# A change to a kernel

A Trainium2 kernel in raw Bass. Each change is traced through the code before it is run; then its result is given, and at the end why.

## The inputs

The reference program's inputs, by name, type and shape:

~~~text
x: float32 [16, 128, 256]
ctx_2048: float32 [16, 128, 256]
mask_BxS2_bf1: bool [16, 128]
mask_Bx1xSxS2_ff0: float32 [16, 1, 128, 128]
mask_BxS2_ik0: int32 [16, 128]
L0_xattn_ln1_w: float32 [256]
L0_xattn_ln1_b: float32 [256]
L0_xattn_q_w: float32 [256, 256]
L0_xattn_q_b: float32 [256]
L0_xattn_k_w: float32 [256, 256]
L0_xattn_k_b: float32 [256]
L0_xattn_v_w: float32 [256, 256]
L0_xattn_v_b: float32 [256]
L0_xattn_cproj_w: float32 [256, 256]
L0_xattn_cproj_b: float32 [256]
L0_xattn_ln2_w: float32 [256]
L0_xattn_ln2_b: float32 [256]
L0_xattn_fc_w: float32 [256, 1024]
L0_xattn_fc_b: float32 [1024]
L0_xattn_proj_w: float32 [1024, 256]
L0_xattn_proj_b: float32 [256]
L1_xattn_Wq: float32 [256, 256]
L1_xattn_bq: float32 [256]
L1_xattn_Wk: float32 [256, 64]
L1_xattn_bk: float32 [64]
L1_xattn_Wv: float32 [256, 64]
L1_xattn_bv: float32 [64]
L1_xattn_Wo: float32 [256, 256]
L1_xattn_bo: float32 [256]
L1_xattn_gamma: float32 [256]
L1_xattn_beta: float32 [256]
L2_xattn_q_w: float32 [256, 256]
L2_xattn_q_b: float32 [256]
L2_xattn_kv_w: float32 [256, 512]
L2_xattn_kv_b: float32 [512]
L2_xattn_out_w: float32 [256, 256]
L2_xattn_out_b: float32 [256]
L2_xattn_postnorm_w: float32 [256]
L2_xattn_mlp_w1: float32 [256, 1024]
L2_xattn_mlp_b1: float32 [1024]
L2_xattn_mlp_w2: float32 [1024, 256]
L2_xattn_mlp_b2: float32 [256]
L3_xattn_Wq: float32 [256, 256]
L3_xattn_Wk: float32 [256, 256]
L3_xattn_Wv: float32 [256, 256]
L3_xattn_Wo: float32 [256, 256]
L3_xattn_ln_gamma: float32 [256]
L3_xattn_ln_beta: float32 [256]
L3_xattn_gate: float32 [1]
~~~

## The kernel

This version passes the check below. Parts that the changes do not touch are left out, as marked.

~~~python
from contextlib import ExitStack
import numpy as np
import concourse.bass as bass
from concourse import mybir
B = 16
T = 128
D = 256
DT = D // 128
INNER = 4 * D
FT = INNER // 128
G = 2
GT = G * T
GROUPS = B // G
# ... lines 14 to 20 stand in the diff
    def __init__(self, name, heads, head, kv_heads, key_tiles, unit, scale, eps, ln_x=False, ln_c=False,
                 load_ct=False, store_ct=False, mlp=False, float_mask=False):
        self.name, self.heads, self.head, self.kv_heads = name, heads, head, kv_heads
        self.key_tiles, self.unit, self.scale, self.eps = key_tiles, unit, scale, eps
        self.ln_x, self.ln_c, self.load_ct, self.store_ct = ln_x, ln_c, load_ct, store_ct
        self.mlp, self.float_mask = mlp, float_mask
        self.group = heads // kv_heads
        self.kc = kv_heads * head
        self.k_rows, self.k_tiles = min(self.kc, 128), -(-self.kc // 128)
        self.units = [(b, h) for b in range(G) for h in range(0, heads, unit)]
        self.prefix = name + "_xattn_"
        self.place, first = {}, 0
# ... lines 33 to 42 left out
ITERS = GROUPS * len(LAYERS)
# ... lines 44 to 56 left out
def layer_of(i):
    return LAYERS[i // GROUPS]
# ... lines 59 to 119 left out
    total, done, at, low, placed = sum(c for _, c in work), 0.0, 0, {}, {}
# ... lines 121 to 127 left out
        at = min(max(at, want, low), places - 1)
# ... lines 129 to 132 left out
class Signal:
    def __init__(self, sem, step=1):
        self.sem, self.step, self.count, self.risen = sem, step, {}, set()
    def plan(self, keys):
        for key in keys:
            assert key not in self.count, key
            self.count[key] = len(self.count) + 1
    def rise(self, key):
        assert key in self.count and key not in self.risen, key
        self.risen.add(key)
        return self.sem, self.step
    def at(self, key):
        return self.step * self.count[key]
def xattn_program(nc, ins, out):
# ... lines 147 to 149 left out
    with ctx:
        def sb(name, shape, dt=F32):
            return ctx.enter_context(nc.sbuf_tensor(name, shape, dt))
# ... lines 153 to 155 left out
        def signal(name, step=1):
            signals.append(Signal(ctx.enter_context(nc.semaphore(name)), step))
            return signals[-1]
        def f32(ap):
            return ap.bitcast(F32)
# ... lines 161 to 165 left out
        w_big = [sb(f"w_big_{x}", [128, BIG_COLS], F32R) for x in ("hi", "lo")]
        w_small = [sb(f"w_small_{x}", [128, SMALL_COLS], F32R) for x in ("hi", "lo")]
        stacks = [sb(f"stacks{s}", [128, 48 * GT], BF16) for s in range(2)]
# ... lines 169 to 174 left out
        z_odd = sb("z_odd", [128, 512])
        x_tok = [sb(f"x_tok{s}", [128, G, D]) for s in range(2)]
        norm = sb("norm", [128, G, D])
        heads_out = [sb(f"heads_out{s}", [128, G, D]) for s in range(2)]
        x_hi, x_lo = (sb(f"x_{x}", [128, DT, GT], F32R) for x in ("hi", "lo"))
        c_hi, c_lo = (sb(f"c_{x}", [128, DT, GT], F32R) for x in ("hi", "lo"))
        p_hi, p_lo = (sb(f"p_{x}", [128, DT, GT], F32R) for x in ("hi", "lo"))
        hid_hi, hid_lo = (sb(f"hid_{x}", [128, FT, GT], F32R) for x in ("hi", "lo"))
        t32 = [sb(f"t32_{s}", [128, DT, GT]) for s in range(4)]
        parts = [sb(f"parts{s}", [128, 3, DT, GT], BF16) for s in range(2)]
        raw = [sb(f"raw{s}", [128, 512]) for s in range(2)]
# ... lines 186 to 192 stand in the diff
        variance = {f: sb(f"variance_{f}", [128, G]) for f in "xp"}
        rstd = {f: sb(f"rstd_{f}", [128, G]) for f in "xp"}
        minus_half = sb("minus_half", [128, G])
        spare = sb("spare", [128, 2])
# ... lines 197 to 203 stand in the diff
                     for x in ("v", "o", "gamma", "beta")})
        cols = {layer.name: sb(f"cols_{layer.name}", [128, 12 + FT]) for layer in LAYERS}
        Q_COL, K_COL, W1_COL, B1_COL, W2_COL, B2_COL, F_COL = 0, 2, 4, 6, 8, 10, 12
        gate = sb("gate", [128, 2 + B])
        key_ok = sb("key_ok", [B, 3])
        mask_f = heads_out[1][0:B, 0, 0:T]
        mask_i32 = heads_out[1][0:B, 0, T:2 * T].bitcast(mybir.dt.int32)
        mask_u8 = heads_out[1][0:B, 1, 0:T // 4].bitcast(mybir.dt.uint8)
        mask_b = heads_out[1][0:B, 1, 64:64 + T].bitcast(BF16).rearrange("p (m t) -> p m t", m=2)
        ps_a = [ctx.enter_context(nc.psum_tensor(f"ps_a{i}", [128, 512], F32)) for i in range(2)]
# ... lines 214 to 223 left out
        units = [(i, b, h0) for i in range(ITERS) for b, h0 in layer_of(i).units]
        N = len(units)
        first_unit = [units.index((i,) + layer_of(i).units[0]) for i in range(ITERS)]
        last_unit = [first_unit[i] + len(layer_of(i).units) - 1 for i in range(ITERS)]
        before = {i: [key for key, _ in side_work(i)] for i in (-2, -1)}
# ... lines 229 to 233 left out
        side = before[-2] + before[-1] + [key for n in range(N) for h in range(2) for key in beside[n, h]] + behind
# ... lines 235 to 238 left out
        projected = [key for key in side if key[0] in ("Q", "K")]
        temps = [key for key in side if key[0] in ("TX", "TC", "TO", "TL", "F", "Q", "K")]
        temp_of = {key: n for n, key in enumerate(temps)}
# ... lines 242 to 251 stand in the diff
        of_layer = {layer.name: [("W",) + c for c in CHUNKS[layer.name]] for layer in LAYERS}
        late_keys = [key for key in chunk_keys if key[1] != "L0"]
        def low_by_dve(key):
# ... lines 255 to 272 left out
            return g.sem, g.at(was)
        def att_bank(key):
            return ps_d[att_use_of[key] % 2]
# ... lines 276 to 284 stand in the diff
        const_loaded.plan(["u8", "i32", "gate"])
        bias_stored = signal("bias_stored", 16)
        bias_stored.plan(["bias", "ok"])
        factor_loaded = signal("factor_loaded", 16)
        factor_loaded.plan(["ok"])
# ... lines 290 to 315 left out
        bias_cleared = signal("bias_cleared")
# ... lines 317 to 329 left out
        mt_full, mt_out = signal("mt_full"), signal("mt_out")
# ... lines 331 to 334 left out
        s_full.plan([key for key in side if in_psum(key) and not (key[0] == "M" and key[2] == 0)])
# ... lines 336 to 343 left out
        w_lo.plan([key for key in chunk_keys if not low_by_dve(key)])
        w_lo_dve.plan([key for key in chunk_keys if low_by_dve(key) and key[1] != "L3"])
# ... lines 346 to 362 left out
        c_loaded.plan([i for i in range(ITERS) if not layer_of(i).load_ct])
        ct_loaded.plan([(i, x) for i in range(ITERS) if layer_of(i).load_ct for x in ("hi", "lo")])
        ct_stored.plan([(i, x) for i in range(ITERS) if layer_of(i).store_ct for x in ("hi", "lo")])
        residual_ready.plan([key[1] for key in side if key[0] == "RB"])
        mlp_bias_added.plan([key[1] for key in side if key[0] == "MB"])
# ... lines 368 to 388 left out
        def q_stack(i):
            layer = layer_of(i)
            return stacks[i % 2][:, 0:layer.heads * GT].rearrange("p (h t) -> p h t", t=GT)
        def k_stack(i):
            layer = layer_of(i)
            first, n = layer.heads, layer.key_tiles * layer.kv_heads
            return stacks[i % 2][:, first * GT:(first + n) * GT].rearrange("p (k h t) -> p k h t", k=layer.key_tiles,
                                                                           t=GT)
# ... lines 397 to 405 left out
        def stationary_values(i, block, h):
            layer = layer_of(i)
            first = (block * layer.kv_heads + h) * (layer.head + 1)
# ... lines 409 to 430 left out
        def homes(key, part):
# ... lines 432 to 438 left out
            to = weight(matrix, layer)[part][:, tile, :]
# ... lines 440 to 442 left out
        def turned_homes(key, part):
# ... lines 444 to 446 left out
            for into in range(DT):
                of = d[:, 128 * into:128 * into + 128]
                if matrix in ("q", "k"):
                    n = 128 // layer.head
                    to = by_dimension(weight(matrix, layer)[part][:, into, :], layer.heads)
# ... lines 452 to 484 left out
        for layer in LAYERS:
# ... lines 486 to 488 left out
        with nc.Block() as block:
            @block.sync
            def _(sp):
# ... lines 492 to 495 left out
                def load_chunk(key):
                    _, name, matrix, tile, c0, width = key
                    n = late_keys.index(key)
                    sp.wait_ge(*low_made(late_keys[n - 2] if n >= 2 else of_layer["L0"][15 + 2 * n]))
                    sp.dma_start(staged(key), ins[name + "_xattn_" + MATRICES[name][matrix]][
                        128 * tile:128 * tile + 128, c0:c0 + width]).then_inc(*raw_loaded[n % 2].rise(key))
                def write_parts(key):
                    i, layer, s = key[1], layer_of(key[1]), key[1] % 2
                    of = parts[projected.index(key) % 2]
                    sp.wait_ge(parts_ready.sem, parts_ready.at(key))
                    if key[0] == "Q":
                        if i >= 2:
                            sp.wait_ge(q_stacked[s].sem, q_stacked[s].at((i - 2, 2)))
# ... lines 509 to 511 left out
                    k, rows_n, n = key[2], layer.k_rows, 3 * layer.k_tiles
                    if i >= 2:
                        sp.wait_ge(k_stacked[s].sem, k_stacked[s].at(last_key_load(i - 2)))
                    sp.dma_start(k_dram[s][k][0:n * rows_n * GT].rearrange("(n r k) -> r n k", r=rows_n, k=GT),
                                 of[:].rearrange("r p t k -> r (p t) k") if layer.k_tiles == DT else
                                 of[0:rows_n, :, 0, :]).then_inc(*k_written[s][k].rise(i))
                def stack_queries(i):
                    layer, s = layer_of(i), i % 2
                    if i >= 2:
                        sp.wait_ge(b_full.sem, b_full.at((last_unit[i - 2], 1)))
                    sp.wait_ge(q_written[s].sem, q_written[s].at(i))
                    part = layer.head * layer.heads * GT
                    for n, (p0, slot, count) in enumerate(Q_SLOTS):
                        sp.dma_start(q_stack(i)[slot * layer.head:(slot + count) * layer.head, :, :],
                                     q_dram[s][p0 * part:(p0 + count) * part].rearrange(
                                         "(r h k) -> r h k", h=layer.heads, k=GT)).then_inc(*q_stacked[s].rise((i, n)))
                def stack_keys(i):
                    layer, s, g = layer_of(i), i % 2, i % GROUPS
                    part = layer.head * layer.kv_heads * GT
                    for k in range(layer.key_tiles):
                        sp.wait_ge(k_written[s][k].sem, k_written[s][k].at(i))
                        for n, (p0, slot, count) in enumerate(K_SLOTS):
                            sp.dma_start(k_stack(i)[slot * layer.head:(slot + count) * layer.head, k, :, :],
                                         k_dram[s][k][p0 * part:(p0 + count) * part].rearrange(
                                             "(r h k) -> r h k", h=layer.kv_heads, k=GT)).then_inc(
                                *k_stacked[s].rise((i, k, n)))
                    if not layer.float_mask:
                        if i == 0:
                            sp.wait_ge(bias_stored.sem, bias_stored.at("ok"))
                        row = bias_dram[1 if layer.key_tiles == 2 else 0, g * GT:(g + 1) * GT]
                        sp.dma_start(k_stack(i)[PR:PR + 1, 0, :, :], row.rearrange(
                            "(o h t) -> o h t", o=1, h=1).broadcast_to([1, layer.kv_heads, GT])).then_inc(
                            *k_stacked[s].rise((i, "bias")))
                def store_ct(i):
                    if layer_of(i).store_ct:
                        sp.wait_ge(lo_ready.sem, lo_ready.at(("TC", i)))
                        for n, (x, t) in enumerate((("hi", c_hi), ("lo", c_lo))):
                            sp.dma_start(ct_dram[i, n, :, :], f32(flat(t[:]))).then_inc(*ct_stored.rise((i, x)))
                def store_y(i):
                    layer = layer_of(i)
                    if layer.float_mask:
                        sp.wait_ge(y_scaled.sem, y_scaled.at(i))
                    else:
                        key = ("M", i, 0) if layer.mlp else ("O", i)
                        g = s_out[use_of[key] % 2]
                        sp.wait_ge(g.sem, g.at(key))
                    of = norm if layer.float_mask else x_tok[i % 2]
                    sp.dma_start(tokens(x_dram[i // GROUPS + 1], i), of[:]).then_inc(*y_stored[i % 2].rise(i))
                early = of_layer["L0"]
                sp.dma_start(x_in[:], tokens(x_dram[0], 0)).then_inc(*x_loaded.rise(0))
                for key in early[0:4]:
                    load_first(key)
                sp.dma_start(c_tok[:], tokens(ins["ctx_2048"], 0)).then_inc(*c_loaded.rise(0))
                sp.dma_start(mask_u8, ins["mask_BxS2_bf1"]).then_inc(*const_loaded.rise("u8"))
                sp.dma_start(mask_i32, ins["mask_BxS2_ik0"]).then_inc(*const_loaded.rise("i32"))
                sp.dma_start(gate[:, 0:1], ins["L3_xattn_gate"].partition_broadcast(128)).then_inc(
# ... lines 568 to 572 left out
                sp.wait_ge(const_ready.sem, const_ready.at("ok"))
                sp.dma_start(bias_dram.rearrange("m (b t) -> b m t", b=B), mask_b).then_inc(*bias_stored.rise("bias"))
                sp.dma_start(ok_dram.unsqueeze(1), key_ok[:, 0:1]).then_inc(*bias_stored.rise("ok"))
# ... lines 576 to 578 left out
                sp.dma_start(gate[:, 2:2 + B], ok_dram.partition_broadcast(128)).then_inc(*factor_loaded.rise("ok"))
# ... lines 580 to 582 left out
                for i in range(ITERS + 1):
# ... lines 584 to 597 left out
                    for key in of_layer["L0"][14:] if i == 0 else ():
                        n = of_layer["L0"].index(key) - 12
                        sp.wait_ge(*low_made(of_layer["L0"][8 + n // 2 - 1 if n < 6 else 13]))
# ... lines 601 to 604 left out
                for s in range(2):
                    sp.wait_ge(y_stored[s].sem, y_stored[s].at(ITERS - 2 + s))
            @block.tensor
            def _(pe):
# ... lines 609 to 627 left out
                def transposed_projection(key, matrix, source, tiles, rows_n):
                    d = take(key)
                    hi, lo = weight(matrix, layer_of(key[1]))
                    for t in range(tiles):
                        cut = slice(rows_n * t, rows_n * t + rows_n)
# ... lines 633 to 636 left out
                def projection(key, matrix, source, width):
                    d = take(key)
                    hi, lo = weight(matrix, layer_of(key[1]))
                    for b in range(G):
                        cut = slice(b * T, b * T + T)
# ... lines 642 to 646 left out
                def inputs_ready(i, of_x):
# ... lines 648 to 650 left out
                    elif layer.load_ct:
                        pe.wait_ge(ct_loaded.sem, ct_loaded.at((i, "lo")))
                    else:
                        pe.wait_ge(lo_ready.sem, lo_ready.at(("TC", i)))
                def side_step(key):
# ... lines 656 to 703 left out
                    elif kind == "F":
# ... lines 705 to 710 left out
                        hi, lo = weight("f", layer_of(i))
                        for j in range(2):
                            cut = slice((2 * c + j) * 128, (2 * c + j) * 128 + 128)
# ... lines 714 to 717 left out
                    elif kind == "M":
# ... lines 719 to 723 left out
                        hi, lo = weight("m", layer_of(i))
                        cut = slice(b * T, b * T + T)
# ... lines 726 to 730 left out
                def att_take(key):
                    n = att_use_of[key]
                    if n >= 2:
                        kind, u = att_uses[n - 2]
                        g = {"MT": mt_out, "PV": pv_out, "OT": ot_out}[kind]
                        pe.wait_ge(g.sem, g.at(u))
                    return att_bank(key)
                def scores_for_maxima(n, f):
                    i, b, h0 = units[n]
                    layer, s, cut = layer_of(i), i % 2, slice(b * T, b * T + T)
                    U, KT = layer.unit, layer.key_tiles
                    if n == first_unit[i] and f == 0:
                        pe.wait_ge(q_stacked[s].sem, q_stacked[s].at((i, 2)))
                        pe.wait_ge(k_stacked[s].sem, k_stacked[s].at(last_key_load(i)))
# ... lines 745 to 759 stand in the diff
                    d = att_take(("MT", n))
                    nc.tensor.transpose(d[:, 0:64].bitcast(BF16), m_parts[:, n % 2, :], ident_b[:]).then_inc(
                        *mt_full.rise(n))
                def scores_less_maxima(n):
                    i, b, h0 = units[n]
                    layer, cut = layer_of(i), slice(b * T, b * T + T)
                    pe.wait_ge(mt_out.sem, mt_out.at(n))
                    for f in range(2):
                        if n >= 1:
                            pe.wait_ge(b_out.sem, b_out.at((n - 1, f)))
                        d = ps_b[f]
# ... lines 771 to 779 stand in the diff
                        if n >= 1:
                            pe.wait_ge(b_out.sem, b_out.at((n - 1, f)))
                        pe.wait_ge(z_less[f].sem, z_less[f].at(n))
                        for j in range(4):
                            last = nc.tensor.transpose(ps_b[f][:, j * T:(j + 1) * T],
                                                       z_half(n, f)[:, j * T:(j + 1) * T], ident[:])
                        last.then_inc(*b_full.rise((n, f)))
                def weighted_values(n):
                    i, b, h0 = units[n]
                    layer, KT = layer_of(i), layer_of(i).key_tiles
# ... lines 790 to 796 left out
                    for k in range(KT):
                        for u in range(layer.unit):
                            half, j = (k, u) if KT == 2 else (u // 4, u % 4)
                            e = probs[:, (2 * n + half) % 4, j * T:(j + 1) * T]
                            last = nc.tensor.matmul(
                                d[32 * (u % 4):32 * (u % 4) + 32, (u // 4) * T:(u // 4) * T + T],
                                stationary_values(i, b * KT + k, (h0 + u) // layer.group), e, start=k == 0,
                                stop=k == KT - 1)
                    last.then_inc(*pv_full.rise(n))
                def turn_outputs(n):
                    pe.wait_ge(pv_out.sem, pv_out.at(n))
                    d = att_take(("OT", n))
                    for j in range(layer_of(units[n][0]).unit // 4):
                        last = nc.tensor.transpose(d[:, j * T:(j + 1) * T], o_t[:, n % 2, j * T:(j + 1) * T], ident[:])
                    last.then_inc(*ot_full.rise(n))
                pe.wait_ge(eye_ready.sem, eye_ready.at("eye"))
                for key in before[-2] + before[-1]:
# ... lines 814 to 823 stand in the diff
                    if n < N:
                        for key in beside[n, 0]:
                            side_step(key)
                        if is_masked(n):
                            turn_scores(n)
                        else:
                            scores_less_maxima(n)
                    if n >= 2:
# ... lines 832 to 837 stand in the diff
                for key in behind:
                    side_step(key)
            @block.scalar
            def _(act):
# ... lines 842 to 846 left out
                def evacuate(key, layer, w_col=None, b_col=None):
                    to = temp(key)
# ... lines 849 to 851 left out
                    if w_col is None:
                        nc.scalar.activation(flat(to[:]), d[:], ACT.Copy).then_inc(*left(key))
# ... lines 854 to 861 left out
                def side_step(key):
# ... lines 863 to 897 left out
                    elif kind in ("Q", "K"):
# ... lines 899 to 906 left out
                        rows_n, tiles, col = (128, DT, Q_COL) if kind == "Q" else (layer.k_rows, layer.k_tiles, K_COL)
# ... lines 908 to 943 left out
                def load_ct(i):
                    if layer_of(i).load_ct:
                        g = i % GROUPS
                        act.wait_ge(s_full.sem, s_full.at(("V", i - 1, 0)))
                        act.wait_ge(ct_stored.sem, ct_stored.at((GROUPS - 1, "lo")))
# ... lines 949 to 967 left out
                def load_columns(layer):
                    g = cols_loaded[layer.name]
                    for n, (to, of) in enumerate(column_loads(layer)):
                        with nc.allow_non_contiguous_dma(reason="a few hundred elements, once in a layer"):
                            act.dma_start(to, of).then_inc(*g.rise(n))
                def maxima_less_scores(n):
                    act.wait_ge(a_out.sem, a_out.at((n, 1)))
                    for j in range(4):
# ... lines 976 to 981 stand in the diff
                act.wait_ge(eye_ready.sem, eye_ready.at("half"))
                nc.scalar.activation(act_spare[:, 1:2], minus_half[:, 0:1], ACT.Exp)
# ... lines 984 to 989 left out
                with nc.allow_non_contiguous_dma(reason="a few hundred elements, once"):
                    act.dma_start(v_bias_dram.unsqueeze(1), ins["L2_xattn_kv_b"].rearrange(
                        "(n e) -> n e", e=2)[:, 1:2]).then_inc(*v_bias_stored.rise("v"))
# ... lines 993 to 1007 stand in the diff
                        for f in range(2):
                            act.wait_ge(b_full.sem, b_full.at((n, f)))
                            nc.scalar.activation(probs[:, (2 * n + f) % 4, :], ps_b[f][:], ACT.Exp,
                                                 scale=-1.0 if is_masked(n) and f else 1.0).then_inc(
                                *b_out.rise((n, f)))
                        if n == first_unit[units[n][0]]:
                            if real(units[n][0] - 1):
                                load_residual(units[n][0] - 1)
                            if real(units[n][0] + 1):
                                load_mask(units[n][0] + 1)
                    if n:
                        act.wait_ge(pv_full.sem, pv_full.at(n - 1))
                        width = layer_of(units[n - 1][0]).unit * 32
                        nc.scalar.activation(o_t[:, (n - 1) % 2, 0:width], att_bank(("PV", n - 1))[:, 0:width],
# ... lines 1022 to 1027 stand in the diff
                load_residual(ITERS - 1)
                for key in behind:
                    side_step(key)
            @block.vector
            def _(dve):
# ... lines 1033 to 1037 left out
                def tick():
                    steps["n"] += 1
                    return step_sem, 1
                def here():
                    dve.wait_ge(step_sem, steps["n"])
                def norm_stats(f, i, source, eps, square):
                    for b in range(G):
                        nc.vector.bn_stats(out=stats[f][:, b, :], in_=source[:, b, :]).then_inc(*tick())
                    here()
                    for b in range(G):
                        nc.vector.bn_aggr(out=moments[f][:, b, :], in_=stats[f][:, b, :]).then_inc(*tick())
                    here()
                    if square:
                        nc.vector.tensor_tensor(out=variance[f][:], in0=moments[f][:, :, 0], in1=moments[f][:, :, 0],
                                                op=ALU.mult).then_inc(*tick())
                        here()
                        nc.vector.scalar_tensor_tensor(
                            out=variance[f][:], in0=moments[f][:, :, 1], scalar=eps, in1=variance[f][:], op0=ALU.add,
                            op1=ALU.add).then_inc(*spread_ready[f].rise(i))
                    else:
                        nc.vector.tensor_scalar(variance[f][:], moments[f][:, :, 1], eps, None, ALU.add).then_inc(
# ... lines 1059 to 1069 left out
                def high_half(key, hi):
                    g = s_out[use_of[key] % 2]
                    dve.wait_ge(g.sem, g.at(key))
                    nc.vector.tensor_copy(hi, temp(key)[:]).then_inc(*hi_ready.rise(key))
                def side_step(key):
                    kind, i = key[0], key[1]
                    if kind == "W" and key[1] == "L3":
                        scale = LAYERS[3].scale if key[2] == "q" else 1.0
                        dve.wait_ge(w_hi.sem, w_hi.at(key))
                        for n, ((of, lo), (_, hi)) in enumerate(zip(turned_homes(key, 1), turned_homes(key, 0))):
                            last = nc.vector.scalar_tensor_tensor(out=lo, in0=of, scalar=scale, in1=f32(hi),
                                                                  op0=ALU.mult, op1=ALU.subtract)
                            if n == 0:
                                last.then_inc(*tick())
# ... lines 1084 to 1102 left out
                    elif kind == "TC":
                        if layer_of(i).store_ct and i > 0:
                            dve.wait_ge(ct_stored.sem, ct_stored.at((i - 1, "lo")))
# ... lines 1106 to 1110 left out
                    elif kind in ("Q", "K"):
                        layer, n = layer_of(i), projected.index(key)
                        d = bank(key)
                        rows_n, tiles, col = (128, DT, Q_COL) if kind == "Q" else (layer.k_rows, layer.k_tiles, K_COL)
# ... lines 1115 to 1118 left out
                        for t in range(tiles):
# ... lines 1120 to 1128 left out
                            if t < tiles - 1:
                                last.then_inc(*tick())
# ... lines 1131 to 1134 left out
                        nc.vector.tensor_copy(parts[n % 2][0:rows_n, 1, 0:tiles, :], of[0:rows_n, 0:tiles, :]).then_inc(
                            *p1_ready.rise(key))
                    elif kind == "V":
# ... lines 1138 to 1140 left out
                        to = value_columns(i)
                        if i % GROUPS < 2 and layer.name != "L3" and k == 0:
                            nc.vector.memset(to[:, :, :, layer.head:layer.head + 1], 1.0).then_inc(*tick())
# ... lines 1144 to 1146 left out
                        for b in range(G):
# ... lines 1148 to 1154 left out
                            if b < G - 1:
                                last.then_inc(*tick())
# ... lines 1157 to 1162 left out
                    elif kind == "O":
                        layer, s = layer_of(i), i % 2
                        h = x_tok[s]
                        if layer.name == "L3":
                            dve.wait_ge(residual_loaded[s].sem, residual_loaded[s].at(i))
                            d = full(key)
                            for b in range(G):
# ... lines 1170 to 1173 left out
                                if b < G - 1:
                                    last.then_inc(*tick())
# ... lines 1176 to 1180 left out
                        nc.vector.tensor_tensor(out=flat(h[:]), in0=d[:], in1=flat(h[:]), op=ALU.add).then_inc(*left(key))
# ... lines 1182 to 1192 left out
                    elif kind == "M" and key[2] == 1:
# ... lines 1194 to 1196 left out
                        nc.vector.tensor_tensor(out=flat(h[:]), in0=d[:], in1=flat(h[:]), op=ALU.add).then_inc(*left(key))
                def maxima(n):
                    i, b, h0 = units[n]
                    layer = layer_of(i)
                    U, p = layer.unit, n % 2
                    if layer.float_mask:
# ... lines 1203 to 1206 left out
                        for f in range(2):
                            dve.wait_ge(a_full.sem, a_full.at((n, f)))
                            nc.vector.tensor_copy(spare[:, f:f + 1], minus_half[:, 0:1])
                            for j in range(4):
                                u = 4 * f + j
                                last = nc.vector.tensor_tensor_reduce(
                                    out=z_half(n, f)[:, j * T:(j + 1) * T], in0=ps_a[f][:, j * T:(j + 1) * T],
                                    in1=mask_tok[i % 2][:, b, :], scale=1.0, scalar=-LARGEST, op0=ALU.add,
                                    op1=ALU.max, accum_out=m_neg[:, p, u:u + 1])
                                if j < 3:
                                    last.then_inc(*tick())
                            last.then_inc(*a_out.rise((n, f)))
                        return
                    for f in range(2):
                        dve.wait_ge(a_full.sem, a_full.at((n, f)))
                        nc.vector.tensor_reduce(
                            out=m_neg[:, p, f * (U // 2):(f + 1) * (U // 2)],
# ... lines 1224 to 1232 stand in the diff
                    layer = layer_of(i)
                    U, HD = layer.unit, layer.head
                    if n == first_unit[i] and i >= 2:
                        dve.wait_ge(s_full.sem, s_full.at(("TO", i - 2)))
                    if n == first_unit[i] and i == 1:
                        dve.wait_ge(bias_stored.sem, bias_stored.at("ok"))
                    dve.wait_ge(ot_full.sem, ot_full.at(n))
                    d = att_bank(("OT", n))[:, 0:U * 32].rearrange("p (h e) -> p h e", e=32)
                    nc.vector.reciprocal(r_inv[:, n % 2, 0:U].unsqueeze(2), d[:, :, HD:HD + 1]).then_inc(*tick())
                    here()
                    nc.vector.tensor_tensor(
# ... lines 1244 to 1263 stand in the diff
                    nc.vector.tensor_reduce(out=key_ok[:, 1:2], in_=mask_f, axis=AX.X, op=ALU.add).then_inc(
                        *const_ready.rise("count"))
                    nc.vector.tensor_scalar(mask_b[:, 0, :], mask_f, 0.0, -BIG, ALU.is_equal, ALU.mult).then_inc(
                        *const_ready.rise("bias0"))
                    nc.vector.tensor_scalar(mask_b[:, 1, :], mask_i32, 0.0, -BIG, ALU.is_equal, ALU.mult).then_inc(
                        *const_ready.rise("bias1"))
                    dve.wait_ge(const_ready.sem, const_ready.at("bias1"))
                    nc.vector.reciprocal(key_ok[:, 2:3], key_ok[:, 1:2]).then_inc(*const_ready.rise("inverse"))
                    dve.wait_ge(const_ready.sem, const_ready.at("inverse"))
                    nc.vector.tensor_scalar(key_ok[:, 0:1], key_ok[:, 2:3], 0.0, 1.0, ALU.mult, ALU.add).then_inc(
# ... lines 1274 to 1279 left out
                def later_vectors():
                    scale_query_bias(LAYERS[1])
                    dve.wait_ge(factor_loaded.sem, factor_loaded.at("ok"))
                    dve.wait_ge(tanh_ready.sem, tanh_ready.at("gate"))
                    nc.vector.tensor_scalar(gate[:, 2:2 + B], gate[:, 2:2 + B], gate[:, 1:2], None,
                                            ALU.mult).then_inc(*const_ready.rise("factors"))
# ... lines 1286 to 1294 left out
                for n in range(N + 2):
                    if n == first_unit[1]:
                        later_vectors()
# ... lines 1298 to 1305 stand in the diff
                        maxima(n + 1)
                    for h in range(2):
                        if h == 1 and n >= 2:
                            divide(n - 2)
                        for key in beside[n, h] if n < N else ():
# ... lines 1311 to 1314 left out
            def _(pool):
# ... lines 1316 to 1319 left out
                def low_half(key, hi, lo):
                    pool.wait_ge(hi_ready.sem, hi_ready.at(key))
                    nc.gpsimd.tensor_tensor(out=lo, in0=temp(key)[:], in1=f32(hi), op=ALU.subtract).then_inc(
                        *lo_ready.rise(key))
                def side_step(key):
# ... lines 1325 to 1339 left out
                    elif kind == "F":
                        cut = slice(2 * key[2], 2 * key[2] + 2)
                        low_half(key, hid_hi[:, cut, :], hid_lo[:, cut, :])
                    elif kind in ("Q", "K"):
                        layer, n = layer_of(i), projected.index(key)
                        rows_n, tiles = (128, DT) if kind == "Q" else (layer.k_rows, layer.k_tiles)
# ... lines 1346 to 1350 left out
                    elif kind == "RB":
# ... lines 1352 to 1354 left out
                        to = x_tok[s]
                        if layer.name == "L2":
                            to = norm
# ... lines 1358 to 1362 left out
                        nc.gpsimd.tensor_tensor(out=to[:], in0=x_tok[s][:], in1=repeat(rows[layer.name, "o"][:], G),
                                                op=ALU.add).then_inc(*residual_ready.rise(i))
                    elif kind == "O" and layer_of(i).name != "L3":
                        power("p", i)
                    elif kind == "NP" and layer_of(i).float_mask:
# ... lines 1368 to 1371 left out
                        nc.gpsimd.tensor_tensor(out=norm[:], in0=norm[:], in1=repeat(rows["L1", "beta"][:], G),
                                                op=ALU.add).then_inc(*y_scaled.rise(i))
                    elif kind == "MB":
                        s = i % 2
                        pool.wait_ge(norm_ready["p"].sem, norm_ready["p"].at(i))
                        nc.gpsimd.tensor_tensor(out=x_tok[s][:], in0=x_tok[s][:],
                                                in1=repeat(rows[layer_of(i).name, "m"][:], G), op=ALU.add).then_inc(
                            *mlp_bias_added.rise(i))
                def scores_less_maxima(n):
                    pool.wait_ge(a_out.sem, a_out.at((n, 0)))
                    z = z_half(n, 0).rearrange("p (h k) -> p h k", h=4)
                    nc.gpsimd.tensor_tensor(out=z, in0=z, in1=m_neg[:, n % 2, 0:4].unsqueeze(2).broadcast_to(
                        [128, 4, T]), op=ALU.subtract).then_inc(*z_less[0].rise(n))
                nc.gpsimd.memset(ident[:], 0.0).then_inc(*eye_ready.rise("zero"))
# ... lines 1386 to 1416 left out
~~~

## The check

Each version is built for the chip and then run in the instruction-level simulator with its race detector on. The run must end, and the outputs must be finite and agree with the reference within bounds. A version can fail by a data race, a semaphore race, a deadlock, NaN or inf, wrong values, a read of memory that it has not written, or a refusal by the build. The simulator fills memory that was never written with NaN and refuses most reads of bytes that still belong to an earlier tile.

## Change 1, to the kernel above

~~~diff
--- before.py
+++ after.py
@@ -14,7 +14,7 @@
 BIG = 3.0e38
 LARGEST = float(np.finfo(np.float32).max)
 PR = 96
-ROWS = 97
+ROWS, MAX_ROWS = 97, 113
 Q_SLOTS = ((0, 0, 3), (0, 3, 2), (0, 5, 1))
 K_SLOTS = ((1, 0, 1), (0, 1, 1), (0, 2, 1), (0, 3, 3))
 class Layer:
@@ -186,7 +186,6 @@
         o_t = sb("o_t", [128, 2, 256])
         m_neg = sb("m_neg", [128, 2, 8])
         m_parts = sb("m_parts", [128, 2, 128], BF16)
-        m_rows = sb("m_rows", [128, 2, 128], BF16)
         r_inv = sb("r_inv", [128, 2, 8])
         stats = {f: sb(f"stats_{f}", [128, G, 6]) for f in "xp"}
         moments = {f: sb(f"moments_{f}", [128, G, 2]) for f in "xp"}
@@ -197,7 +196,6 @@
         act_spare = sb("act_spare", [128, 2])
         ident = sb("ident", [128, 128])
         ident_b = sb("ident_b", [128, 128], BF16)
-        select = sb("select", [128, 8, 128], BF16)
         rows = {("L0", x): sb(f"row_{x}", [128, D]) for x in ("v", "o", "m")}
         rows.update({("L2", x): rows["L0", x] for x in ("v", "o", "m")})
         rows.update({("L1", x): sb(f"row_L1_{x}", [128, LAYERS[1].kc if x == "v" else D])
@@ -242,10 +240,10 @@
         def is_masked(n):
             return 0 <= n < N and layer_of(units[n][0]).float_mask
         att_uses = []
-        for n in range(N + 2):
-            att_uses += [("MT", n)] if n < N and not is_masked(n) else []
+        for n in range(-1, N + 2):
             att_uses += [("OT", n - 2)] if n >= 2 else []
             att_uses += [("PV", n - 1)] if 1 <= n <= N else []
+            att_uses += [("MT", n + 1)] if n + 1 < N and not is_masked(n + 1) else []
         att_use_of = {key: n for n, key in enumerate(att_uses)}
         halves = [(n, f) for n in range(N) for f in range(2)]
         chunk_keys = [key for key in side if key[0] == "W"]
@@ -276,9 +274,9 @@
         eye_ready = signal("eye_ready")
         eye_ready.plan(["zero", "half", "eye"])
         const_ready = signal("const_ready")
-        const_ready.plan(["eye_b", "select", "mask_f", "count", "bias0", "bias1", "inverse", "ok", "factors"])
+        const_ready.plan(["eye_b", "mask_f", "count", "bias0", "bias1", "inverse", "ok", "factors"])
         cleared = signal("cleared")
-        cleared.plan(["no_max", "v0", "v1", "k0", "k1", "one0", "one1"])
+        cleared.plan(["no_max", "m_one", "v0", "v1", "one0", "one1", "k0", "k1"])
         tanh_ready = signal("tanh_ready")
         tanh_ready.plan(["gate"])
         const_loaded = signal("const_loaded", 16)
@@ -745,15 +743,16 @@
                         if i - GROUPS in masked and i < 2 * GROUPS + 2:
                             pe.wait_ge(bias_cleared.sem, bias_cleared.at(s))
                         if i < 2:
-                            pe.wait_ge(cleared.sem, cleared.at("one1"))
+                            pe.wait_ge(cleared.sem, cleared.at(f"k{i}"))
                     if n >= 1:
                         pe.wait_ge(a_out.sem, a_out.at((n - 1, f)))
+                    rows_n = PR if layer.float_mask else ROWS
                     for j in range(U // 2):
                         h = h0 + f * (U // 2) + j
                         last = nc.tensor.matmul(
-                            ps_a[f][:, j * KT * T:(j + 1) * KT * T], q_stack(i)[0:ROWS, h, cut],
-                            k_stack(i)[0:ROWS, :, h // layer.group, cut] if KT == 2 else
-                            k_stack(i)[0:ROWS, 0, h // layer.group, cut])
+                            ps_a[f][:, j * KT * T:(j + 1) * KT * T], q_stack(i)[0:rows_n, h, cut],
+                            k_stack(i)[0:rows_n, :, h // layer.group, cut] if KT == 2 else
+                            k_stack(i)[0:rows_n, 0, h // layer.group, cut])
                     last.then_inc(*a_full.rise((n, f)))
                 def turn_maxima(n):
                     pe.wait_ge(m_ready.sem, m_ready.at(n))
@@ -771,9 +770,8 @@
                         for j in range(4):
                             u, k = (j, f) if layer.key_tiles == 2 else (4 * f + j, 0)
                             to = d[:, j * T:(j + 1) * T]
-                            nc.tensor.matmul(to, k_stack(i)[0:ROWS, k, (h0 + u) // layer.group, cut],
-                                             q_stack(i)[0:ROWS, h0 + u, cut], start=True, stop=False)
-                            last = nc.tensor.matmul(to, select[:, u, :], m_rows[:, n % 2, :], start=False, stop=True)
+                            last = nc.tensor.matmul(to, k_stack(i)[0:MAX_ROWS, k, h0 + u, cut],
+                                                    q_stack(i)[0:MAX_ROWS, h0 + u, cut])
                         last.then_inc(*b_full.rise((n, f)))
                 def turn_scores(n):
                     for f in range(2):
@@ -814,10 +812,8 @@
                     side_step(key)
                 for f in range(2):
                     scores_for_maxima(0, f)
-                pe.wait_ge(const_ready.sem, const_ready.at("select"))
+                turn_maxima(0)
                 for n in range(N + 2):
-                    if n < N and not is_masked(n):
-                        turn_maxima(n)
                     if n + 1 < N:
                         for f in range(2):
                             scores_for_maxima(n + 1, f)
@@ -832,6 +828,8 @@
                         turn_outputs(n - 2)
                     if 1 <= n <= N:
                         weighted_values(n - 1)
+                    if n + 1 < N and not is_masked(n + 1):
+                        turn_maxima(n + 1)
                     if n < N:
                         for key in beside[n, 1]:
                             side_step(key)
@@ -976,6 +974,14 @@
                         z = z_half(n, 1)[:, j * T:(j + 1) * T]
                         last = nc.scalar.activation(z, z, ACT.Identity, scale=-1.0, bias=m_neg[:, n % 2, 4 + j:5 + j])
                     last.then_inc(*z_less[1].rise(n))
+                def keep_maxima(n):
+                    act.wait_ge(mt_full.sem, mt_full.at(n))
+                    i, b, h0 = units[n]
+                    U, rows_n = layer_of(i).unit, MAX_ROWS - PR
+                    of = att_bank(("MT", n))[0:rows_n, 0:64].bitcast(BF16)
+                    nc.scalar.activation(q_stack(i)[PR:MAX_ROWS, h0:h0 + U, b * T:b * T + T],
+                                         of.unsqueeze(1).broadcast_to([rows_n, U, T]), ACT.Copy).then_inc(
+                        *mt_out.rise(n))
                 load_columns(LAYERS[0])
                 act.wait_ge(const_loaded.sem, const_loaded.at("gate"))
                 nc.scalar.activation(gate[:, 1:2], gate[:, 0:1], ACT.Tanh).then_inc(*tanh_ready.rise("gate"))
@@ -993,15 +999,12 @@
                 load_columns(LAYERS[1])
                 load_columns(LAYERS[3])
                 act.wait_ge(*last_low(LAYERS[0], ("o",)))
+                keep_maxima(0)
                 for n in range(N + 1):
                     if n == first_unit[11]:
                         act.wait_ge(v_bias_stored.sem, v_bias_stored.at("v"))
                         act.wait_ge(mlp_bias_added.sem, mlp_bias_added.at(GROUPS - 1))
                         load_columns(LAYERS[2])
-                    if n < N and not is_masked(n):
-                        act.wait_ge(mt_full.sem, mt_full.at(n))
-                        nc.scalar.activation(m_rows[:, n % 2, :], att_bank(("MT", n))[:, 0:64].bitcast(BF16),
-                                             ACT.Copy).then_inc(*mt_out.rise(n))
                     if n < N:
                         for key in beside[n, 0]:
                             side_step(key)
@@ -1022,6 +1025,8 @@
                                              ACT.Copy).then_inc(*pv_out.rise(n - 1))
                     if is_masked(n + 1):
                         maxima_less_scores(n + 1)
+                    elif n + 1 < N:
+                        keep_maxima(n + 1)
                     if n < N:
                         for key in beside[n, 1]:
                             side_step(key)
@@ -1224,9 +1229,10 @@
                             in_=ps_a[f][:].rearrange("p (h k) -> p h k", h=U // 2), axis=AX.X, op=ALU.max,
                             negate=True).then_inc(*a_out.rise((n, f)))
                     dve.wait_ge(a_out.sem, a_out.at((n, 1)))
-                    nc.vector.tensor_copy(m_parts[:, p, 0:U], m_neg[:, p, 0:U]).then_inc(*tick())
+                    hi, lo = (slice(c + h0 % 8, c + h0 % 8 + U) for c in (1, 9))
+                    nc.vector.tensor_copy(m_parts[:, p, hi], m_neg[:, p, 0:U]).then_inc(*tick())
                     here()
-                    nc.vector.tensor_tensor(out=m_parts[:, p, 8:8 + U], in0=m_neg[:, p, 0:U], in1=m_parts[:, p, 0:U],
+                    nc.vector.tensor_tensor(out=m_parts[:, p, lo], in0=m_neg[:, p, 0:U], in1=m_parts[:, p, hi],
                                             op=ALU.subtract).then_inc(*m_ready.rise(n))
                 def divide(n):
                     i, b, h0 = units[n]
@@ -1244,20 +1250,23 @@
                         out=by_head(heads_out[i % 2][:, b, h0 * HD:(h0 + U) * HD], layer), in0=d[:, :, 0:HD],
                         in1=r_inv[:, n % 2, 0:U].unsqueeze(2).broadcast_to([128, U, HD]), op=ALU.mult).then_inc(
                         *ot_out.rise(n))
+                def pick_maxima(s, first, sem, step):
+                    to = stacks[s][PR:MAX_ROWS, first * GT:(first + 16) * GT].rearrange("p (o h t) -> p o h t", o=2,
+                                                                                      t=GT)
+                    hi, lo = (ident[PR:MAX_ROWS, PR + c:PR + c + 8].unsqueeze(1).unsqueeze(3).broadcast_to(
+                        [MAX_ROWS - PR, 2, 8, GT]) for c in (1, 9))
+                    nc.vector.tensor_tensor(out=to, in0=hi, in1=lo, op=ALU.add).then_inc(sem, step)
                 def clear_and_mask():
+                    nc.vector.memset(m_parts[:], 0.0).then_inc(*cleared.rise("no_max"))
+                    dve.wait_ge(cleared.sem, cleared.at("no_max"))
+                    nc.vector.memset(m_parts[:, :, 0:1], 1.0).then_inc(*cleared.rise("m_one"))
                     for s in range(2):
                         nc.vector.memset(values[s][:], 0.0).then_inc(*cleared.rise(f"v{s}"))
-                    nc.vector.memset(m_parts[:], 0.0).then_inc(*cleared.rise("no_max"))
-                    for s in range(2):
-                        nc.vector.memset(f32(stacks[s][:, 32 * GT:48 * GT]), 0.0).then_inc(*cleared.rise(f"k{s}"))
                     for s in range(2):
                         nc.vector.memset(stacks[s][PR:PR + 1, 0:16 * GT], 1.0).then_inc(*cleared.rise(f"one{s}"))
                     dve.wait_ge(eye_ready.sem, eye_ready.at("eye"))
                     nc.vector.tensor_copy(ident_b[:], ident[:]).then_inc(*const_ready.rise("eye_b"))
-                    nc.vector.tensor_tensor(
-                        out=select[:], in0=ident[:, 0:8].unsqueeze(2).broadcast_to([128, 8, 128]),
-                        in1=ident[:, 8:16].unsqueeze(2).broadcast_to([128, 8, 128]), op=ALU.add).then_inc(
-                        *const_ready.rise("select"))
+                    pick_maxima(0, 16, *cleared.rise("k0"))
                     dve.wait_ge(const_loaded.sem, const_loaded.at("gate"))
                     nc.vector.tensor_copy(mask_f, mask_u8).then_inc(*const_ready.rise("mask_f"))
                     dve.wait_ge(const_ready.sem, const_ready.at("mask_f"))
@@ -1298,8 +1307,9 @@
                     for s in range(2):
                         if n == first_unit[2 * GROUPS - 1 + s] + 1:
                             dve.wait_ge(b_full.sem, b_full.at((n - 2, 1)))
-                            nc.vector.memset(stacks[s][PR:PR + 1, 40 * GT:48 * GT], 0.0).then_inc(
-                                *bias_cleared.rise(s))
+                            pick_maxima(s, 32, *bias_cleared.rise(s))
+                    if n == 1:
+                        pick_maxima(1, 16, *cleared.rise("k1"))
                     if n == first_unit[12]:
                         scale_query_bias(LAYERS[2])
                     if n + 1 < N:
~~~

### Trace

1. The diff, hunk by hunk.
 - Constants: `MAX_ROWS = 113` is added.
 - Buffers: `m_rows` and `select` are removed.
 - `att_uses` is reordered: within a trip OT n-2, PV n-1, MT n+1, over two PSUM banks.
 - Semaphore plans: "select" leaves `const_ready`; `cleared` gains "m_one", and k0, k1 move last.
 - `scores_for_maxima`: the wait becomes `k{i}`, and the contraction is 96 rows for a float mask, else 97.
 - `scores_less_maxima`: one matmul over 113 rows, with key index `h0 + u`.
 - PE and ACT loops: `turn_maxima(n+1)` and the new `keep_maxima(n+1)` run one unit ahead.
 - `maxima`: hi and lo go to columns 1+h0%8 and 9+h0%8 of `m_parts`.
 - `clear_and_mask`: the zero memset of `stacks[s][:, 32*GT:48*GT]` goes; `pick_maxima(0, 16)` comes.
 - DVE loop: `pick_maxima(s, 32)` replaces the row memset of 40..48, and `pick_maxima(1, 16)` runs at n == 1.

2. Does the new algebra hold? `m_parts` column 0 is 1.0, columns 1..8 are high parts and 9..16 low parts. Transposed, they are partitions 0..16, which ACT copies to rows 96..112 of the query stack. Row 96 stays 1.0, which keeps the bias. In `pick_maxima`, c=1 takes identity columns 97..104 and c=9 takes 105..112. Head h therefore has ones at rows 97+h%8 and 105+h%8, and zero at row 96. For h0=8, U=8 the destination columns are 1..8, and keys 8..15 repeat the pattern. Other columns are finite and meet zeros. The sum is score plus hi plus lo of the negated maximum.

3. Are the operands legal? `keep_maxima` reads PSUM partitions 0..16 and writes SBUF partitions 96..112 on ACT, which may read PSUM. `pick_maxima` has both SBUF inputs starting at partition 96, so the quadrant rule of the Trainium skill's Vector engine page is kept. `ident` is 128 wide and the last column used is 112, inside it.

4. Can the bank order deadlock? At trip n=2, PE takes OT 0, then PV 1, then MT 3. MT 3 needs `ot_out(0)`, which is raised by `divide(0)` at h == 1 of DVE trip 2, after `maxima(3)`. ACT waits `pv_full(1)` before `keep_maxima(3)`, matching PE. The first trip is MT 0 then MT 1, both without a wait, and `turn_maxima(0)` precedes the loop as `keep_maxima(0)` does. At the end, n+1 < N guards both sides. A masked n+1 skips the transpose in `att_uses`, PE and ACT alike. No cycle is seen in the printed waits.

5. Does ACT's write to q row 96 race PE's earlier read of it? `a_full(n)` leads to `a_out`, `m_ready`, the transpose and `mt_full(n)`, so the unit's own first matmul is finished. The next unit reads other heads or the other batch. `scores_less_maxima(n)` waits `mt_out.at(n)`, which closes the other side.

6. Does `pick_maxima` race the bias DMA on row 96? Slot 0: `pick_maxima(0, 16)` precedes the mask work on DVE, and the store waits `const_ready.at("ok")`. Slot 1: the pick comes at n == 1, while `stack_keys(1)` waits only `k_written` (the `bias_stored` wait is under `if i == 0`). If K of iteration 1 passes DVE at n >= 1, the order follows from DVE's queue and the `parts_ready` chain. The placement of that side work is left out, so this remains open and cannot be called a fault.

7. What relied on the removed memset? The memset covered all 128 partitions of stack places 32..47. Its users come from layer geometry. `heads_out` is D=256 wide and `h0 * HD:(h0 + U) * HD` fills it, so heads × head = 256. Six slots must stay under row 96, so head is at most 16: either 16 heads of 16 or 32 heads of 8. The layer table is left out, so the float mask layer (L1, by `rows["L1", "beta"]`) must be placed by other lines.

8. Old code multiplied rows 0:97 for L1 too. Query row 96 was 1.0 in places 0..15, and `stack_keys` writes no bias row for a float mask. With 16 heads, L1's keys would start at place 16, where row 96 still held L0's bias of up to -3e38 from groups 6 and 7. The old version would then be wrong wherever that bias is not zero, yet it passed. If L0's keys sit at 16..31 (as `pick_maxima(0, 16)` needs), L1's keys likely lie where row 96 was zeroed, at place 32 or above. `first = layer.heads` then gives 32 heads, and head is 8.

9. Cross-check: the old row clear covered just 40..47 after L1's iterations, so something in L1 dirties those places (probably `z_half`, whose body is left out). That fits 32 query heads and 8 key heads, places 32..39. L0 with 16 heads and one key tile uses 0..31 only.

10. Which rows of L1's key stack are written? `K_SLOTS` covers slots 0..5, and destination rows are `slot * layer.head` up to 6*8 = 48. So rows 0..47 of places 32..39 are filled. Rows 48..95 had been zero by the memset; they absorbed the stale L0 queries left in rows 48..95 of places 0..15. L0 never writes places 32..39. The new picks at 32 write rows 96..112 only, from `first_unit[15] + 1` on, after most of L1 has run.

11. Does the new contraction avoid them? `rows_n = PR if layer.float_mask else ROWS` gives 96. The slice `k_stack(i)[0:96, 0, ...]` at i=8 includes rows 48..95. No printed line writes those bytes of stack 0 after the memset is gone. Query rows 48..95 of places 16..31 are also without an L0 query writer, though L0's keys fill them. The first read is `scores_for_maxima(first_unit[8], 0)`: a matmul over never-written SBUF.

12. The transition to L2, briefly: `pick_maxima(0, 32)` waits `b_full(n-2, 1)`, the last unit of iteration 14, and PE waits `bias_cleared`. Places 16..31 keep their picks, since L1's queries stay in rows 0..47. This part closes.

13. Weighing: the algebra, bank rotation and operands hold. The slot 1 bias order is possible trouble but unseen. The removed memset is the stronger fault, certain if the inferred head size of 8 is right: the masked layer's keys would be read in rows 48..95 that nobody writes. The forecast is a read of never-written memory at iteration 8.

Verdict before the run: it reads memory that it has not written, or goes out of bounds (chance of passing: 27 in 100).

### Result

The version failed with a data race.

~~~text
RaceCondition: Single-core race (core 0)
WRITE(stacks1) without proper synchronization with prior op WRITE(stacks1) that updates k_stacked1 to 80, but this WRITE only waited on k_stacked1 >= 0. The prior op is SDMA packets on HWDGE queue of SP (qSPDynamicHW) engines 0,1,2,3,4,5,6,7,8,9,10,11,12,13,14,15 (#39 on engine 0).
Prior Instruction I-103 :  SP DMACopy out=[dt.bfloat16@stacks1_set+1183744:[[12288, 1], [256, 16], [1, 256]]] in=[dt.bfloat16@key_bias_set+256:[[256, 1], [0, 16], [1, 256]]] queue=qSPDynamicHW mode=Copy oob_is_err=True cce_op=AluOpType.bypass single_packet=False ant_dge_precooked=False  update:S[k_stacked1]+=16
Current Instruction I-15186 : DVE TensorTensor out=[dt.bfloat16@stacks1_set+1183744:[[12288, 17], [1, 4096]]] in=[dt.float32@ident_set+12385:[[128, 17], [0, 2], [1, 8], [0, 256]], dt.float32@ident_set+12393:[[128, 17], [0, 2], [1, 8], [0, 256]]] op=AluOpType.add  update:S[cleared]++1
~~~

## Trying a fix

Step 6 left this order open. The DVE write I-15186 covers 17 partitions and 4096 columns of `stacks1`: `pick_maxima(1, 16)` under `if n == 1`. The earlier SP write I-103 reads `key_bias` from 256, so it is the bias row of iteration 1. Its count of 80 on `k_stacked1` is four key slots plus the bias, 5 × 16. DVE waits for none of it, so the late pick could wipe the bias in row 96. The change moved this initialisation out of `clear_and_mask`, where the old memset stood. The pick must precede the bias; ahead of `const_ready` "ok" it does, through SP's `bias_stored` wait at i == 0. Separately, the removed memset likely left rows 48 to 95 of L1's keys unwritten; bounding the contraction by the six filled slots covers that.

~~~diff
--- before.py
+++ after.py
@@ -747,5 +747,5 @@
                     if n >= 1:
                         pe.wait_ge(a_out.sem, a_out.at((n - 1, f)))
-                    rows_n = PR if layer.float_mask else ROWS
+                    rows_n = 6 * layer.head if layer.float_mask else ROWS
                     for j in range(U // 2):
                         h = h0 + f * (U // 2) + j
@@ -1267,5 +1267,6 @@
                     dve.wait_ge(eye_ready.sem, eye_ready.at("eye"))
                     nc.vector.tensor_copy(ident_b[:], ident[:]).then_inc(*const_ready.rise("eye_b"))
-                    pick_maxima(0, 16, *cleared.rise("k0"))
+                    for s in range(2):
+                        pick_maxima(s, 16, *cleared.rise(f"k{s}"))
                     dve.wait_ge(const_loaded.sem, const_loaded.at("gate"))
                     nc.vector.tensor_copy(mask_f, mask_u8).then_inc(*const_ready.rise("mask_f"))
@@ -1309,6 +1310,4 @@
                             dve.wait_ge(b_full.sem, b_full.at((n - 2, 1)))
                             pick_maxima(s, 32, *bias_cleared.rise(s))
-                    if n == 1:
-                        pick_maxima(1, 16, *cleared.rise("k1"))
                     if n == first_unit[12]:
                         scale_query_bias(LAYERS[2])
~~~

Both picks now precede the mask work on DVE, and SP waits for its result before the first bias row, so iteration 1's bias lands last. The order of `cleared`, k0 then k1, matches its plan. For the masked layer `6 * layer.head` is exactly the rows that six slots fill: 48 for head 8, 96 for head 16. The remaining risk is a fault in left-out lines or at the turn into L2 that this early stop hid. Chance of passing: 80 in 100.

The patched version passed the check.

The pass confirms that the `stacks1` race is cured; the patched version was not run on a chip. It gives up the late placement of the second pick at `n == 1`. The try says that the change "moved this initialisation": the old memset covered places 32 to 47, and the pick on 16 to 31 is new. The `6 * layer.head` hunk guesses at left-out lines, and no run tested it alone.

## Why change 1 failed

The deciding rule, from the message and the code, is that overlapping writes on two queues must be ordered by waits, direct or through a chain.

A chip could be harmed. At row 96, identity columns 97 to 112 are all zero, so a late pick erases the bias. PE's waits, for `k1` and for the last key load (whose definition is left out), come after that, so it would score masked keys as unmasked (not run). Before the change no printed clear touched this row of places 16 to 31: the memset covered 32 to 47 and the ones covered 0 to 15.

The trace in hindsight. Step 6 found the pair and the missing wait, then stopped: "this remains open and cannot be called a fault". It looked only for an order from the K chain that would put the pick first. It did not test the other order. `pick_maxima(1, 16, *cleared.rise("k1"))` has no wait on `k_stacked`, and `before[-2] + before[-1]` shows side work running ahead of unit 0, though which keys it holds is left out. PE's wait for `k1` orders PE, not the DMA. That was enough to rank the race first.

Steps 7 to 11 forecast another fault, which would come only at iteration 8, with an inferred head of 8. The race stopped the run first, so this was not run. The patched version's `6 * layer.head` limits the contraction to the rows that `K_SLOTS` fills. By the printed lines the patched version does not have that fault, but its pass does not show that the failing version had it: the layer table is left out, and with a head of 16 the hunk changes nothing.

To carry over. When an initialising write moves from the prologue into a loop or grows over new rows, list every write that another queue makes to those bytes and require that waits, direct or through a chain, order the two writers; a reader that waits for both does not order them.
